# A change to a kernel

A Trainium2 kernel in raw Bass. Each change is traced through the code before it is run; then its result is given, and at the end why.

## The inputs

From the reference program:

~~~python
kernel_name = 'mk_vit_tower_d2_tok_img512_r4_47bc6d'
~~~

The reference program's inputs, by name, type and shape:

~~~text
x: float32 [128, 3, 176, 208]
L0_tok_W: float32 [128, 768]
L0_tok_b: float32 [128]
L0_tok_cls_token: float32 [1, 1, 128]
L0_tok_pos_emb: float32 [1, 144, 1]
L0_attn_ln_w: float32 [128]
L0_attn_ln_b: float32 [128]
L0_attn_in_proj_w: float32 [768, 128]
L0_attn_in_proj_b: float32 [768]
L0_attn_conv_w: float32 [256, 1, 4]
L0_attn_conv_b: float32 [256]
L0_attn_delta_w: float32 [256, 128]
L0_attn_delta_b: float32 [256]
L0_attn_state_mix: float32 [256]
L0_attn_skip_scale: float32 [256]
L0_attn_out_proj_w: float32 [128, 256]
L0_attn_out_proj_b: float32 [128]
L0_ffn_mr_w: float32 [3, 128, 128]
L0_ffn_mr_b: float32 [3, 128]
L0_ffn_mv_w: float32 [3, 128, 128]
L0_ffn_mv_b: float32 [3, 128]
L0_ffn_mv_alpha: float32 [3]
L0_ffn_gate_w: float32 [128, 8]
L0_ffn_gate_b: float32 [8]
L0_ffn_e_w1: float32 [8, 128, 512]
L0_ffn_e_b1: float32 [8, 512]
L0_ffn_e_w2: float32 [8, 512, 128]
L0_ffn_e_b2: float32 [8, 128]
L0_ffn_ln1_g: float32 [128]
L0_ffn_ln1_b: float32 [128]
L0_ffn_ln2_g: float32 [128]
L0_ffn_ln2_b: float32 [128]
L0_ffn_ln3_g: float32 [128]
L0_ffn_ln3_b: float32 [128]
L1_attn_w_qkv: float32 [128, 384]
L1_attn_b_qkv: float32 [384]
L1_attn_w_out: float32 [128, 128]
L1_attn_b_out: float32 [128]
L1_ffn_Wg: float32 [128, 16]
L1_ffn_bg: float32 [16]
L1_ffn_We: float32 [16, 128, 128]
L1_ffn_be: float32 [16, 128]
~~~

## The kernel

This version passes the check below. Parts that the changes do not touch are left out, as marked.

~~~python
from contextlib import ExitStack
import numpy as np
import concourse.bass as bass
from concourse import mybir
F32 = mybir.dt.float32
I32 = mybir.dt.int32
BF16 = mybir.dt.bfloat16
ALU = mybir.AluOpType
ACT = mybir.ActivationFunctionType
AX_X = mybir.AxisListType.X
D = 128
PATCH = 16
CHANNELS = 3
KC = CHANNELS * PATCH * PATCH // 128
GW, GH = 176 // PATCH, 208 // PATCH
NPATCH = GW * GH
S = NPATCH + 1
IMGS = 4
T = IMGS * S
T2 = T // 2
G = 96
NG = T // G
E = 8
# ... lines 24 to 32 left out
KW = 96
KPAD = 224
NWIN = (NQB + 1) // 2
# ... lines 36 to 98 left out
    return where, np.concatenate([np.asarray(v, np.float32) for v in parts.values()], axis=1)
def build(nc, images, a):
    tokens, REGION, NB = sizes(images)
    ITERS = images // (2 * IMGS)
# ... lines 103 to 106 left out
    with ExitStack() as ctx:
        def sem(name):
            return ctx.enter_context(nc.semaphore(name))
        def sems(name):
            return [sem(f"{name}{s}") for s in range(2)]
        def sb(name, shape, dt=F32, where=ctx):
            return where.enter_context(nc.sbuf_tensor(name, shape, dt))
# ... lines 114 to 117 left out
        P = [[ctx.enter_context(nc.psum_tensor(f"psum{s}{k}", [128, 2, 512], F32)) for k in range(2)]
             for s in range(2)]
        def pv(s, k):
            return P[s][k][:, :, 0:T2]
        def two(ap):
            return ap.rearrange("p (g n) -> p g n", g=2)
        def four(ap):
            return ap.rearrange("p (m n) -> p m n", m=IMGS)
# ... lines 126 to 133 left out
        def C(name):
            o, n = cw[name]
            return cst[:, o:o + n]
        def R(name):
            o, n = rw[name]
            return crow[:, o:o + n]
        def V(name, k=0):
            o, n = COLS[name]
            return col[:, o + k:o + k + 1]
# ... lines 143 to 145 left out
        slots = sb("slots", [G, ITERS * 4 * NG])
        weights = sb("weights", [G, ITERS * 4 * NG])
        out_rows = sb("out_rows", [G, ITERS * 4 * NG])
        chosen = sb("chosen", [G, E])
# ... lines 150 to 152 left out
        prep = sem("prep")
        prep_act = sem("prep_act")
        prep_pe = sem("prep_pe")
        consts_ready = sem("consts_ready")
# ... lines 157 to 162 stand in the diff
        def ln_pe(pe, s, src, k):
            for g in range(2):
                last = nc.tensor.matmul(P[s][1][:, g, 0:T2], C("center"), two(src)[:, g, :], start=True, stop=True)
            last.then_inc(centered[s], 1)
# ... lines 167 to 171 left out
        def ln_act_square(act, s, sq, k):
            act.wait_ge(centered[s], k + 1)
            nc.scalar.activation(two(sq), pv(s, 1), ACT.Square).then_inc(squared[s], 1)
        def ln_act_rstd(act, s, r, k, kr):
            act.wait_ge(variance[s], k + 1)
            nc.scalar.activation(two(r), pv(s, 0), ACT.Ln, bias=eps_col[:, 0:1]).then_inc(logvar[s], 1)
            act.wait_ge(logvar[s], kr + 1)
            nc.scalar.activation(r, r, ACT.Exp, scale=-0.5).then_inc(rstd[s], 1)
# ... lines 180 to 183 left out
        w_out = sb("w_out", [128, 2, D], F32, mem_a)
# ... lines 185 to 189 left out
        taps = sb("taps", [128, 8], F32, mem_a)
        conv_b = sb("conv_b", [128, 2], F32, mem_a)
        decay = sb("decay", [128, 2], F32, mem_a)
# ... lines 193 to 198 left out
        xin = pair("xin", [128, KC, IMGS * NPATCH])
        h0, sq, ra, rb = pair("h0", [128, T]), pair("sq", [128, T]), pair("ra", [128, T]), pair("rb", [128, T])
        xn1, xn2, res = pair("xn1", [128, T]), pair("xn2", [128, T]), pair("res", [128, T])
        unit = [[sb(f"unit{s}{u}", [128, T], F32, mem_a) for u in range(8)] for s in range(2)]
        zproj = [[sb(f"zproj{s}{c}", [128, T], F32, mem_a) for c in range(2)] for s in range(2)]
        pj = [[sb(f"pj{s}{c}", [128, IMGS, S + 3], F32, mem_a) for c in range(2)] for s in range(2)]
        acc = [[sb(f"acc{s}{c}", [128, T], F32, mem_a) for c in range(2)] for s in range(2)]
        h1, x2 = pair("h1", [128, T]), pair("x2", [128, T])
        pool2, pool4 = pair("pool2", [128, T // 2]), pair("pool4", [128, T // 4])
        rows = pair("rows", [G, NG, D])
        logit, lmask, cand = pair("logit", [G, NG, E]), pair("lmask", [G, NG, E]), pair("cand", [G, NG, E])
        pick1, pick2, picks = pair("pick1", [G, NG, E]), pair("pick2", [G, NG, E]), pair("picks", [G, NG, E])
        top1, top2, best = pair("top1", [G, NG]), pair("top2", [G, NG]), pair("best", [G, NG])
        wexp, wsum = pair("wexp", [G, NG]), pair("wsum", [G, NG])
# ... lines 213 to 223 stand in the diff
        mv_done, gelu_done = sems("mv_done"), sems("gelu_done")
        x2_stored, logits_done = sems("x2_stored"), sems("logits_done")
        turned, rows_ready, route_step = sems("turned"), sems("rows_ready"), sems("route_step")
        wexp_done, rank_done, slots_ready, scattered = (sems("wexp_done"), sems("rank_done"), sems("slots_ready"),
                                                        sems("scattered"))
# ... lines 229 to 240 stand in the diff
                src = a[src]
# ... lines 242 to 258 stand in the diff
        NLOADS = 10
        def a_prep_vector(v):
            n = [0]
            def step(ins):
                n[0] += 1
                ins.then_inc(prep, 1)
# ... lines 265 to 283 left out
                step(v.tensor_scalar(conv_b[:, c:c + 1], V("conv_b", c), V("skip", c), 2.0, ALU.mult, ALU.mult))
# ... lines 285 to 313 left out
        def a_prep_scalar(act):
            act.wait_ge(loaded, 16 * NLOADS)
            o, _ = COLS["state_mix"]
            nc.scalar.activation(decay[:], col[:, o:o + 2], ACT.Tanh, scale=0.5).then_inc(prep_act, 1)
            act.wait_ge(consts_ready, 1)
            nc.scalar.activation(alpha[:], alpha[:], ACT.Exp).then_inc(prep_act, 1)
        def a_prep_tensor(pe):
            pe.wait_ge(loaded, 16 * NLOADS)
            for u in range(8):
                last = nc.tensor.matmul(P[0][0][:, 0, u:u + 1], w_in[:, u, :], V("ln_b"), start=True, stop=True)
            last.then_inc(prep_pe, 1)
# ... lines 325 to 368 stand in the diff
                    for g in range(2):
                        dst = P[s][0][:, g, 0:T2]
                        nc.tensor.matmul(dst, w_mr[:, 0, :], two(x0[s][:])[:, g, :], start=True, stop=False)
                        nc.tensor.matmul(dst, w_mr[:, 1, :], two(pool2[s][:])[:, g, :].unsqueeze(2)
                                         .to_broadcast([128, T2 // 2, 2]), start=False, stop=False)
# ... lines 374 to 396 left out
                for s in range(2):
                    pe.wait_ge(ffn_step[s], FFN * i + 11)
                    for g in range(NG):
                        last = nc.tensor.matmul(P[s][0][0:G, 0, g * E:(g + 1) * E], x2[s][:, g * G:(g + 1) * G],
                                                w_gate[:], start=True, stop=True)
                    last.then_inc(logits_done[s], 1)
                    for g in range(NG):
# ... lines 404 to 428 stand in the diff
                    nc.scalar.activation(two(rb[s][:]), pv(s, 0), ACT.Ln, bias=eps_col[:, 1:2], scale=1.0 + EPS
                                         ).then_inc(logvar[s], 1)
                    act.wait_ge(logvar[s], RSA * i + 1)
# ... lines 432 to 437 stand in the diff
                        half = u not in DRIVE
                        ins = nc.scalar.activation(two(unit[s][u][:]), pv(s, u % 2), ACT.Tanh,
# ... lines 440 to 446 stand in the diff
                for n in (1, 2):
                    for s in range(2):
# ... lines 449 to 454 stand in the diff
                        nc.scalar.activation(two(view[s][k][:]), pv(s, k % 2), ACT.Gelu_apprx_tanh,
                                             bias=V("mv_b", k)).then_inc(gelu_done[s], 1)
                act.preload_act_table_set("natural_log_exp_and_others")
                for s in range(2):
                    ln_act_square(act, s, sq[s][:], LNA * i + 3)
                for s in range(2):
# ... lines 461 to 526 stand in the diff
                    v.tensor_tensor(two(x0[s][:]), pv(s, 1), two(ra[s][:]), ALU.mult).then_inc(ffn_step[s], 1)
                for s in range(2):
                    v.wait_ge(ffn_step[s], FFN * i + 1)
# ... lines 530 to 535 left out
                for s in range(2):
                    v.wait_ge(mr_done[s], i + 1)
                    v.scalar_tensor_tensor(out=two(pre[s][:]), in0=pv(s, 0), scalar=mr_bias[:, 0:1],
                                           in1=two(x0[s][:]), op0=ALU.add, op1=ALU.add).then_inc(ffn_step[s], 1)
# ... lines 540 to 543 left out
                for s in range(2):
                    v.wait_ge(ffn_step[s], FFN * i + 5)
                    v.tensor_scalar(x1[s][:], x1[s][:], V("ln1_b"), None, ALU.add).then_inc(ffn_step[s], 1)
                for k in range(3):
                    for s in range(2):
                        v.wait_ge(gelu_done[s], 3 * i + k + 1)
                        if k:
                            v.wait_ge(ffn_step[s], FFN * i + 6 + k)
                        v.scalar_tensor_tensor(out=pre[s][:], in0=view[s][k][:], scalar=alpha[:, k:k + 1],
                                               in1=(pre if k else x1)[s][:], op0=ALU.mult, op1=ALU.add
# ... lines 554 to 567 stand in the diff
            done = [[0, 0]]
            def both(make):
                n = done[0][0]
                for s in range(2):
                    if n:
                        v.wait_ge(route_step[s], ROUTE * i + n)
                    make(s).then_inc(route_step[s], 1)
                done[0][0] += 1
            for s in range(2):
                v.wait_ge(logits_done[s], i + 1)
                v.tensor_tensor(logit[s][:], P[s][0][0:G, 0, 0:NG * E].rearrange("p (g e) -> p g e", e=E),
                                RR("gate_b")[0:G, :].unsqueeze(1).to_broadcast([G, NG, E]), ALU.add
                                ).then_inc(route_step[s], 1)
            done[0][0] = 1
            for top, pick, src in ((top1, pick1, logit), (top2, pick2, lmask)):
# ... lines 583 to 586 left out
                both(lambda s: v.tensor_tensor(pick[s][:], cand[s][:], over_e(best[s][:]), ALU.is_equal))
                if top is top1:
                    both(lambda s: v.scalar_tensor_tensor(out=lmask[s][:], in0=pick1[s][:], scalar=-3e38,
                                                          in1=logit[s][:], op0=ALU.mult, op1=ALU.add))
# ... lines 591 to 596 stand in the diff
            def at(tile, s, choice):
                return tile[:, bass.DynSlice(i * 4 * NG + s * 2 * NG + choice * NG, NG)]
# ... lines 599 to 638 stand in the diff
                    for choice in range(2):
                        for g in range(NG):
                            n = choice * NG + g
                            pool.indirect_dma_start(
# ... lines 643 to 648 stand in the diff
        mem_b = ExitStack()
        WCOLS = FF + FC * D + FC + 1
        w_blk = pair("w_blk", [128, WCOLS], F32, mem_b)
# ... lines 652 to 665 left out
        w_landed, r_landed, block_stored = sems("w_landed"), sems("r_landed"), sems("block_stored")
        in_turned, xt_ready, hid_done, hid_ready = (sems("in_turned"), sems("xt_ready"), sems("hid_done"),
                                                    sems("hid_ready"))
        y_done, yt_ready, out_turned, rows_out_ready = (sems("y_done"), sems("yt_ready"), sems("out_turned"),
                                                        sems("rows_out_ready"))
# ... lines 671 to 673 left out
        def b_sync(sp):
            sp.wait_ge(table_ready, 1)
            for s in range(2):
                sp.wait_ge(scattered[s], 16 * 2 * NG * ITERS)
# ... lines 678 to 686 left out
            def load(n, s, k, first):
                if not first:
                    hold(sp, yt_ready[s], k)
                e = sp.value_load(table[0:1, bass.DynSlice(NB + n, 1)], min_val=0, max_val=E - 1)
                sp.dma_start(w_blk[s][:], a["w_exp"][bass.DynSlice(e * 128, 128), :]).then_inc(w_landed[s], 16)
                r = sp.value_load(table[0:1, bass.DynSlice(n, 1)], min_val=0, max_val=E * REGION)
                sp.dma_start(rows_in[s][:].rearrange("p c d -> p (c d)"),
                             expert_in[bass.DynSlice(r, BLK), :].rearrange("(p c) d -> p (c d)", c=CB)
                             ).then_inc(r_landed[s], 16)
# ... lines 696 to 709 left out
        def b_tensor(pe):
            pe.wait_ge(chosen_new, 2 * ITERS)
            for s in range(2):
                pe.wait_ge(rows_ready[s], 2 * ITERS)
                pe.wait_ge(slots_ready[s], ITERS)
            nc.tensor.matmul(YB[0][:, 0:E], C("ones")[0:G, :], chosen[:], start=True, stop=True).then_inc(count_done, 1)
# ... lines 716 to 773 left out
        def b_vector(v):
            n = [0]
            def chain(ins):
                n[0] += 1
                ins.then_inc(table_step, 1)
# ... lines 779 to 802 left out
            chain(v.tensor_tensor(shift[:], shift[:], R("first"), ALU.subtract))
# ... lines 804 to 867 left out
        h_landed, choice_step, gathered = sems("h_landed"), sems("choice_step"), sems("gathered")
        moe_done, trunk_step = sems("moe_done"), sems("trunk_step")
        qk_done, qk_ready = sems("qk_done"), sems("qk_ready")
        val_done, val_ready, qdiag_ready = sems("val_done"), sems("val_ready"), sems("qdiag_ready")
        scores_done, min_ready, ex_ready = sems("scores_done"), sems("min_ready"), sems("ex_ready")
        soft_step = sems("soft_step")
        ext_done, ext_ready, pv_done, own_ready = sems("ext_done"), sems("ext_ready"), sems("pv_done"), sems("own_ready")
        att_ready, proj_done = sems("att_ready"), sems("proj_done")
        bias_done = sem("bias_done")
        tail_step, router_pe, pick_step, pick_exp = (sems("tail_step"), sem("router_pe"), sem("pick_step"),
                                                     sem("pick_exp"))
        gate_ready, wsel_landed = sem("gate_ready"), sems("wsel_landed")
        last_done, out_step, out_stored = sems("last_done"), sems("out_step"), sems("out_stored")
# ... lines 881 to 887 left out
        PICK = 9
        ITEMS = [(u, s) for u in range(NU) for s in range(2)]
        def item(j):
# ... lines 891 to 898 stand in the diff
            tail(0)
            trunk(1)
            if ITERS > 2:
                with eng.Fori(1, ITERS - 1) as i:
# ... lines 903 to 907 left out
        def c_sync(sp):
            for dst, src in ((w_qkv, "w_qkv"), (w_att, "w_att"), (w_g, "w_g")):
                sp.dma_start(dst[:], a[src]).then_inc(loaded_c, 16)
            def load(n):
                for s in range(2):
                    sp.dma_start(h1c[s][:], h1_dram[:, a_range(n, s)]).then_inc(h_landed[s], 16)
                    sp.dma_start(x2c[s][:], x2_dram[:, a_range(n, s)]).then_inc(h_landed[s], 16)
# ... lines 915 to 938 left out
            for s in range(2):
                sp.wait_ge(out_stored[s], 16 * ITERS)
        def c_pool(pool):
            for s in range(2):
                pool.wait_ge(block_stored[s], 16 * (NB // 2))
            def gather(n, s, k):
                pool.indirect_dma_start(
                    out=ycho[s][:, k, :], out_offset=None, in_=expert_out[:, :],
# ... lines 947 to 952 stand in the diff
                    if u >= 2:
                        pool.wait_ge(scores_done[s], NU * i + u - 1)
                    pool.tensor_tensor(
                        qdiag[s][u % 2][:],
                        qs[s][:, u * UB * QB:(u + 1) * UB * QB].rearrange("p (b q) -> p b q", b=UB).unsqueeze(2)
                        .to_broadcast([128, UB, HEADS, QB]),
# ... lines 959 to 971 stand in the diff
                    gather(0, s, k)
            c_steps(pool, lambda n: None, attention, lambda i: None)
        def c_tensor(pe):
# ... lines 975 to 977 left out
            nc.tensor.matmul(P[1][1][:, 1, 0:1], w_att[:], V("v_b"), start=True, stop=True).then_inc(bias_done, 1)
            def moe(n, fresh):
                for s in range(2):
                    pe.wait_ge(gathered[s], 16 * 2 * NG * (n + 1))
                    pe.wait_ge(choice_step[s], 2 * n + 2)
                    if not fresh:
                        pe.wait_ge(logvar[s], RS0 + LNC * n)
                    for g in range(NG):
                        dst = P[s][0][:, g // 3, (g % 3) * G:(g % 3 + 1) * G]
# ... lines 987 to 990 left out
                    last.then_inc(moe_done[s], 1)
# ... lines 992 to 1032 left out
            def last_layer(q):
                pe.wait_ge(pick_step, PICK * (q + 1))
                nc.tensor.matmul(P[1][1][:, 0, 0:NI], C("ones")[0:NI, :], gdiag[:], start=True, stop=True
                                 ).then_inc(router_pe, 1)
                for s in range(2):
                    pe.wait_ge(wsel_landed[s], 16 * IMGS * (q + 1))
# ... lines 1039 to 1044 left out
            def attention(i, last, more):
                def scores(u, s):
                    pe.wait_ge(qdiag_ready[s], NU * i + u + 1)
                    if u == 1 and last:
                        pe.wait_ge(out_step[s], (IMGS + 1) * (i - 1) + IMGS)
# ... lines 1050 to 1052 left out
                    for b in range(UB):
                        n = u * UB + b
                        m, qb = n // NQB, n % NQB
                        done = nc.tensor.matmul(bank[:, b * KW:(b + 1) * KW],
# ... lines 1057 to 1059 left out
                    done.then_inc(scores_done[s], 1)
                def turn(u, s):
                    pe.wait_ge(soft_step[s], SOFT * (NU * i + u + 1))
                    for b in range(UB):
                        done = nc.tensor.transpose(P[s][0][0:KW, 1, b * 128:(b + 1) * 128], ex[s][u % 2][:, b, :],
                                                   C("ident"))
                    done.then_inc(ext_done[s], 1)
                def values(u, s):
# ... lines 1068 to 1071 left out
                    while b < UB:
# ... lines 1073 to 1075 left out
                        done = nc.tensor.matmul(P[s][1][:, 0, b * 128:(b + c) * 128], val[s][:, m * NWIN + j, :],
# ... lines 1077 to 1079 left out
                    done.then_inc(pv_done[s], 1)
# ... lines 1081 to 1094 left out
                for s in range(2):
                    pe.wait_ge(att_ready[s], NU * (i + 1))
                    for g in range(2):
                        done = nc.tensor.matmul(P[s][0][:, g, 0:T2], w_att[:], two(att[s][:])[:, g, :],
                                                start=True, stop=True)
                    done.then_inc(proj_done[s], 1)
# ... lines 1101 to 1113 left out
            for s in range(2):
                pe.wait_ge(tail_step[s], TAIL * ITERS)
            nc.tensor.matmul(P[0][0][0:NI, 0, 0:E2], means[:], w_g[:], start=True, stop=True).then_inc(router_pe, 1)
            last_layer(ITERS - 1)
        def c_scalar(act):
# ... lines 1119 to 1140 left out
            def attention(i, last, more):
                def exps(u, s):
                    act.wait_ge(min_ready[s], NU * i + u + 1)
                    for b in range(UB):
                        done = nc.scalar.activation(ex[s][u % 2][:, b, :], score_bank(u, s)[:, b * KW:(b + 1) * KW],
# ... lines 1146 to 1158 left out
            def pick(i):
# ... lines 1160 to 1171 left out
        def c_vector(v):
# ... lines 1173 to 1212 left out
            def gates(q):
                v.wait_ge(router_pe, 2 * q + 2)
                v.tensor_copy(gate_bc[:], P[1][1][:, 0, 0:NI]).then_inc(gate_ready, 1)
# ... lines 1216 to 1222 left out
            def residual(q, s):
                v.wait_ge(out_step[s], (IMGS + 1) * q + IMGS)
# ... lines 1225 to 1271 left out
            def tail(i):
# ... lines 1273 to 1276 left out
                for s in range(2):
                    v.wait_ge(rstd[s], RS0 + LNC * i + 3)
                    v.tensor_tensor(two(xm[s][:]), pv(s, 1), two(rc[s][:]), ALU.mult).then_inc(tail_step[s], 1)
# ... lines 1280 to 1301 left out
        def c_pick(v, i):
            done = [0]
            def step(ins):
                ins.then_inc(pick_step, 1)
                done[0] += 1
            def settle():
                v.wait_ge(pick_step, PICK * i + done[0])
# ... lines 1309 to 1354 left out
def kernel(**inputs):
# ... lines 1356 to 1360 left out
    def chunks(w, n):
        return w.reshape(n, 128)
    x = f["x"].reshape(steps, IMGS, CHANNELS, GW, PATCH, GH, PATCH).transpose(0, 2, 4, 6, 1, 3, 5)
    x = x.reshape(steps, KC, 128, IMGS * NPATCH).transpose(0, 2, 1, 3)
# ... lines 1365 to 1372 stand in the diff
        "conv_b": f["L0_attn_conv_b"].reshape(2, 128).T, "state_mix": f["L0_attn_state_mix"].reshape(2, 128).T,
        "skip": f["L0_attn_skip_scale"].reshape(2, 128).T, "out_b": f["L0_attn_out_proj_b"], "tok_b": f["L0_tok_b"],
        "cls": f["L0_tok_cls_token"], "mr_b": f["L0_ffn_mr_b"].T, "ln1_g": f["L0_ffn_ln1_g"],
        "ln1_b": f["L0_ffn_ln1_b"], "mv_b": f["L0_ffn_mv_b"].T, "ln2_g": f["L0_ffn_ln2_g"],
# ... lines 1377 to 1408 left out
~~~

## The check

Each version is built for the chip and then run in the instruction-level simulator with its race detector on. The run must end, and the outputs must be finite and agree with the reference within bounds. A version can fail by a data race, a semaphore race, a deadlock, NaN or inf, wrong values, a read of memory that it has not written, or a refusal by the build. The simulator fills memory that was never written with NaN and refuses most reads of bytes that still belong to an earlier tile. The race detector takes semaphore waits and drains, with what follows from them, as order. Queue order serves between TensorE's matmuls and transposes, except in the row-tile case below; on another engine it does not order a compute instruction's write after an earlier compute instruction's read, whatever the distance. It also counts as data races, when nothing orders them, two engines on one PSUM bank and 32-partition quadrant, reads included; two matmuls from different row tiles of one tiling mode into one bank and quadrant; and two Pool instructions in which different Q7 cores both read or both write the same 16 partitions, the cores being counted from each operand's start partition. A wait on an engine's compute instruction covers its earlier compute instructions. Most reads of SBUF or PSUM bytes last written under another tensor's name are refused, padding included.

## Change 1, to the kernel above

~~~diff
--- before.py
+++ after.py
@@ -157,6 +157,8 @@
         centered, squared, variance = sems("centered"), sems("squared"), sems("variance")
         logvar, rstd, normed = sems("logvar"), sems("rstd"), sems("normed")
         held = {"sync": sem("held_sync"), "pool": sem("held_pool")}
+        def first(n):
+            return isinstance(n, int) and n == 0
         def hold(eng, s, value):
             eng.wait_ge(s, value)
             eng.sem_inc(held["pool" if eng is nc.gpsimd else "sync"], 1)
@@ -213,11 +215,11 @@
         newly = pair("newly", [G, E])
         slot = pair("slot", [G, 2 * NG])
         slot_i = pair("slot_i", [G, 2 * NG], I32)
-        DELTA, DRIVE, PROJ, GATE = (0, 1), (2, 3), (4, 5), (6, 7)
+        PROJ, DELTA, DRIVE, GATE = (0, 3), (1, 4), (2, 5), (6, 7)
         x_landed, tok_done, embedded = sems("x_landed"), sems("tok_done"), sems("embedded")
         res_done = sems("res_done")
         unit_done, unit_act = sems("unit_done"), sems("unit_act")
-        delta_step = sems("delta_step")
+        delta_ready, drive_ready = sems("delta_ready"), sems("drive_ready")
         mix_step = sems("mix_step")
         out_done, h1_ready, h1_stored = sems("out_done"), sems("h1_ready"), sems("h1_stored")
         ffn_step, mr_done = sems("ffn_step"), sems("mr_done")
@@ -229,12 +231,18 @@
         chosen_new = sem("chosen_new")
         LNA = 4
         RSA = LNA + 1
-        MIX = 11
+        CONV, STATES = 5, IMGS + 2
+        MIX = 2 * (CONV + STATES)
         FFN = 11
         x0, x1, view = xn1, xn2, [[unit[s][u] for u in (0, 1, 2)] for s in range(2)]
         pre = rb
         def a_range(i, s):
             return bass.DynSlice((2 * i + s) * T, T)
+        def a_steps(eng, step):
+            step(0, True)
+            with eng.Fori(1, ITERS - 1) as i:
+                step(i, True)
+            step(ITERS - 1, False)
         def a_sync(sp):
             for dst, src in ((cst, "cst"), (crow, "crow"), (col, "col"), (row, "row"), (w_tok, "w_tok"),
                              (w_in, "w_in"), (w_out, "w_out"), (w_mr, "w_mr"), (w_mv, "w_mv"), (w_gate, "w_gate")):
@@ -242,17 +250,23 @@
                 if src.shape[0] == 1:
                     src = src.to_broadcast([128, src.shape[1]])
                 sp.dma_start(dst[:], src).then_inc(loaded, 16)
-            with sp.Fori(0, ITERS) as i:
-                for s in range(2):
-                    hold(sp, tok_done[s], i)
-                    sp.dma_start(xin[s][:], a["x"][bass.DynSlice(2 * i + s, 1)].rearrange("o p k n -> (o p) k n")
+            def load(n):
+                for s in range(2):
+                    if not first(n):
+                        hold(sp, tok_done[s], 2 * n)
+                    sp.dma_start(xin[s][:], a["x"][bass.DynSlice(2 * n + s, 1)].rearrange("o p k n -> (o p) k n")
                                  ).then_inc(x_landed[s], 16)
+            def step(i, more):
+                if more:
+                    load(i + 1)
                 for s in range(2):
                     hold(sp, h1_ready[s], i + 1)
                     sp.dma_start(h1_dram[:, a_range(i, s)], h1[s][:]).then_inc(h1_stored[s], 16)
                 for s in range(2):
                     hold(sp, ffn_step[s], FFN * i + 11)
                     sp.dma_start(x2_dram[:, a_range(i, s)], x2[s][:]).then_inc(x2_stored[s], 16)
+            load(0)
+            a_steps(sp, step)
             for s in range(2):
                 sp.wait_ge(h1_stored[s], 16 * ITERS)
                 sp.wait_ge(x2_stored[s], 16 * ITERS)
@@ -325,44 +339,71 @@
         def a_tensor(pe):
             a_prep_tensor(pe)
             pe.wait_ge(consts_ready, 2)
-            with pe.Fori(0, ITERS) as i:
-                for s in range(2):
-                    pe.wait_ge(x_landed[s], 16 * i + 16)
-                    pe.wait_ge(slots_ready[s], i)
+            def embed(n):
+                for s in range(2):
+                    pe.wait_ge(x_landed[s], 16 * n + 16)
+                    if not first(n):
+                        pe.wait_ge(unit_act[s], 8 * n - 1)
                     for g in range(2):
                         for k in range(KC):
                             last = nc.tensor.matmul(P[s][0][:, g, 0:2 * NPATCH], w_tok[:, k, :],
                                                     xin[s][:, k, g * 2 * NPATCH:(g + 1) * 2 * NPATCH],
                                                     start=(k == 0), stop=(k == KC - 1))
-                    last.then_inc(tok_done[s], 1)
+                        last.then_inc(tok_done[s], 1)
+            def ranks(i):
+                for s in range(2):
+                    pe.wait_ge(route_step[s], ROUTE * i + 13)
+                    pe.wait_ge(rows_ready[s], 2 * i + 2)
+                    if s or not first(i):
+                        pe.wait_ge(chosen_new, 2 * i + s)
+                    dst = P[s][1][0:G, 1, 0:NG * E].rearrange("p (g e) -> p g e", e=E)
+                    nc.tensor.matmul(dst, C("before")[0:G, :], picks[s][:], start=True, stop=False)
+                    for g in range(NG - 1):
+                        nc.tensor.matmul(dst[:, g + 1:NG, :], C("ones")[0:G, 0:G],
+                                         picks[s][:, g:g + 1, :].to_broadcast([G, NG - 1 - g, E]),
+                                         start=False, stop=False)
+                    nc.tensor.matmul(dst, C("ones")[0:G, 0:G], chosen[:].unsqueeze(1).to_broadcast([G, NG, E]),
+                                     start=False, stop=True).then_inc(rank_done[s], 1)
+            def step(i, more):
                 for s in range(2):
                     pe.wait_ge(embedded[s], 2 * i + 2)
-                    pe.wait_ge(rows_ready[s], 2 * i)
+                    if not first(i):
+                        pe.wait_ge(rows_ready[s], 2 * i)
                     ln_pe(pe, s, h0[s][:], LNA * i)
                 for s in range(2):
+                    if not first(i):
+                        pe.wait_ge(route_step[s], ROUTE * (i - 1) + 1)
                     ln_pe_var(pe, s, sq[s][:], LNA * i)
                 for u in range(8):
+                    if u == 1 and not first(i):
+                        ranks(i - 1)
                     for s in range(2):
                         if u == 0:
                             pe.wait_ge(normed[s], 2 * i + 2)
+                        if u == 1 and not first(i):
+                            pe.wait_ge(route_step[s], ROUTE * (i - 1) + 16)
                         if u >= 2:
                             pe.wait_ge(unit_act[s], 8 * i + u - 1)
                         for g in range(2):
                             last = nc.tensor.matmul(P[s][u % 2][:, g, 0:T2], w_in[:, u, :], two(xn2[s][:])[:, g, :],
                                                     start=True, stop=True)
                         last.then_inc(unit_done[s], 1)
-                for s in range(2):
-                    pe.wait_ge(mix_step[s], 2 * MIX * (i + 1))
+                if more:
+                    embed(i + 1)
+                for s in range(2):
+                    pe.wait_ge(mix_step[s], MIX * (i + 1))
                     pe.wait_ge(unit_act[s], 8 * i + 8)
                     for g in range(2):
                         for c in range(2):
-                            last = nc.tensor.matmul(P[s][0][:, g, 0:T2], w_out[:, c, :], two(acc[s][c][:])[:, g, :],
+                            last = nc.tensor.matmul(P[s][1][:, g, 0:T2], w_out[:, c, :], two(acc[s][c][:])[:, g, :],
                                                     start=(c == 0), stop=(c == 1))
                     last.then_inc(out_done[s], 1)
                 for s in range(2):
                     pe.wait_ge(h1_ready[s], i + 1)
                     ln_pe(pe, s, h1[s][:], LNA * i + 1)
                 for s in range(2):
+                    if more:
+                        pe.wait_ge(embedded[s], 2 * i + 4)
                     ln_pe_var(pe, s, sq[s][:], LNA * i + 1)
                 for s in range(2):
                     pe.wait_ge(ffn_step[s], FFN * i + 3)
@@ -404,25 +445,23 @@
                         last = nc.tensor.transpose(P[s][1][0:G, g // 4, (g % 4) * 128:(g % 4 + 1) * 128],
                                                    x2[s][:, g * G:(g + 1) * G], C("ident"))
                     last.then_inc(turned[s], 1)
-                for s in range(2):
-                    pe.wait_ge(route_step[s], ROUTE * i + 13)
-                    pe.wait_ge(chosen_new, 2 * i + s)
-                    dst = P[s][0][0:G, 1, 0:NG * E].rearrange("p (g e) -> p g e", e=E)
-                    nc.tensor.matmul(dst, C("before")[0:G, :], picks[s][:], start=True, stop=False)
-                    for g in range(NG - 1):
-                        nc.tensor.matmul(dst[:, g + 1:NG, :], C("ones")[0:G, 0:G],
-                                         picks[s][:, g:g + 1, :].to_broadcast([G, NG - 1 - g, E]),
-                                         start=False, stop=False)
-                    nc.tensor.matmul(dst, C("ones")[0:G, 0:G], chosen[:].unsqueeze(1).to_broadcast([G, NG, E]),
-                                     start=False, stop=True).then_inc(rank_done[s], 1)
+            embed(0)
+            a_steps(pe, step)
+            ranks(ITERS - 1)
         ROUTE = 25
         def a_scalar(act):
             a_prep_scalar(act)
             act.wait_ge(consts_ready, 2)
             act.preload_act_table_set("natural_log_exp_and_others")
-            with act.Fori(0, ITERS) as i:
+            def second_weight(i):
+                for s in range(2):
+                    act.wait_ge(route_step[s], ROUTE * i + 14)
+                    nc.scalar.activation(wexp[s][:], wexp[s][:], ACT.Exp).then_inc(wexp_done[s], 1)
+            def step(i, more):
                 for s in range(2):
                     ln_act_square(act, s, sq[s][:], LNA * i)
+                if not first(i):
+                    second_weight(i - 1)
                 for s in range(2):
                     act.wait_ge(variance[s], LNA * i + 1)
                     nc.scalar.activation(two(ra[s][:]), pv(s, 0), ACT.Ln, bias=eps_col[:, 0:1]).then_inc(logvar[s], 1)
@@ -432,6 +471,7 @@
                     nc.scalar.activation(ra[s][:], ra[s][:], ACT.Exp, scale=-0.5).then_inc(rstd[s], 1)
                     act.wait_ge(logvar[s], RSA * i + 2)
                     nc.scalar.activation(rb[s][:], rb[s][:], ACT.Exp, scale=-0.5).then_inc(rstd[s], 1)
+                act.preload_act_table_set("gelu_apprx_tanh_and_others")
                 for u in range(8):
                     for s in range(2):
                         act.wait_ge(unit_done[s], 8 * i + u + 1)
@@ -440,7 +480,7 @@
                                                    bias=(in_half if half else in_bias)[:, u:u + 1],
                                                    scale=0.5 if half else 1.0)
                         if u in PROJ:
-                            ins = nc.scalar.activation(two(zproj[s][u - PROJ[0]][:]), pv(s, u % 2), ACT.Identity,
+                            ins = nc.scalar.activation(two(zproj[s][PROJ.index(u)][:]), pv(s, u % 2), ACT.Identity,
                                                        bias=in_bias[:, u:u + 1])
                         ins.then_inc(unit_act[s], 1)
                 act.preload_act_table_set("natural_log_exp_and_others")
@@ -449,6 +489,7 @@
                         ln_act_square(act, s, sq[s][:], LNA * i + n)
                     for s in range(2):
                         ln_act_rstd(act, s, ra[s][:], LNA * i + n, RSA * i + n + 1)
+                act.preload_act_table_set("gelu_apprx_tanh_and_others")
                 for k in range(3):
                     for s in range(2):
                         act.wait_ge(mv_done[s], 3 * i + k + 1)
@@ -461,66 +502,85 @@
                     ln_act_rstd(act, s, ra[s][:], LNA * i + 3, RSA * i + 4)
                 for s in range(2):
                     act.wait_ge(turned[s], i + 1)
-                    act.wait_ge(scattered[s], 16 * 2 * NG * i)
+                    if not first(i):
+                        act.wait_ge(scattered[s], 16 * 2 * NG * i)
                     for b, (g0, g1) in enumerate(((0, 4), (4, NG))):
                         nc.scalar.activation(rows[s][:, g0:g1, :].rearrange("p g d -> p (g d)"),
                                              P[s][1][0:G, b, 0:(g1 - g0) * 128], ACT.Copy).then_inc(rows_ready[s], 1)
-                for s in range(2):
-                    act.wait_ge(route_step[s], ROUTE * i + 14)
-                    nc.scalar.activation(wexp[s][:], wexp[s][:], ACT.Exp).then_inc(wexp_done[s], 1)
+            a_steps(act, step)
+            second_weight(ITERS - 1)
         def a_vector(v):
             a_prep_vector(v)
-            with v.Fori(0, ITERS) as i:
-                for s in range(2):
-                    v.wait_ge(tok_done[s], i + 1)
+            def embedding(n):
+                for s in range(2):
+                    if not first(n):
+                        v.wait_ge(res_done[s], n)
                     for g in range(2):
+                        v.wait_ge(tok_done[s], 2 * n + g + 1)
                         v.tensor_tensor(four(h0[s][:])[:, 2 * g:2 * g + 2, 1:S],
                                         P[s][0][:, g, 0:2 * NPATCH].rearrange("p (m n) -> p m n", m=2),
                                         posb[:, 1:S].unsqueeze(1).to_broadcast([128, 2, NPATCH]),
                                         ALU.add).then_inc(embedded[s], 1)
+            def conv(i, c):
+                k = MIX * i + CONV * c
+                for s in range(2):
+                    v.wait_ge(unit_act[s], 8 * i + PROJ[c] + 1)
+                    v.scalar_tensor_tensor(out=pj[s][c][:, :, 3:], in0=four(unit[s][PROJ[c]][:]), scalar=1.0,
+                                           in1=four(zproj[s][c][:]), op0=ALU.add, op1=ALU.mult
+                                           ).then_inc(mix_step[s], 1)
+                for s in range(2):
+                    v.wait_ge(mix_step[s], k + 1)
+                    v.tensor_scalar(four(acc[s][c][:]), pj[s][c][:, :, 3:], taps[:, 4 * c + 3:4 * c + 4],
+                                    conv_b[:, c:c + 1], ALU.mult, ALU.add).then_inc(mix_step[s], 1)
+                for s in range(2):
+                    v.wait_ge(unit_act[s], 8 * i + DELTA[c] + 1)
+                    v.tensor_scalar(unit[s][DELTA[c]][:], unit[s][DELTA[c]][:], 1.0, 2e-4, ALU.add, ALU.max
+                                    ).then_inc(delta_ready[s], 1)
+                for n, tap in enumerate((2, 1, 0)):
+                    for s in range(2):
+                        v.wait_ge(mix_step[s], k + 2 + n)
+                        v.scalar_tensor_tensor(out=four(acc[s][c][:]), in0=pj[s][c][:, :, tap:tap + S],
+                                               scalar=taps[:, 4 * c + tap:4 * c + tap + 1],
+                                               in1=four(acc[s][c][:]), op0=ALU.mult, op1=ALU.add
+                                               ).then_inc(mix_step[s], 1)
+            def states(i, c):
+                k = MIX * i + 2 * CONV + STATES * c
+                for s in range(2):
+                    v.wait_ge(drive_ready[s], 2 * i + c + 1)
+                    for m in range(IMGS):
+                        v.tensor_tensor_scan(four(unit[s][DRIVE[c]][:])[:, m, :],
+                                             decay[:, c:c + 1].to_broadcast([128, S]),
+                                             four(unit[s][DELTA[c]][:])[:, m, :], 0.0, ALU.mult, ALU.add
+                                             ).then_inc(mix_step[s], 1)
+                for s in range(2):
+                    v.wait_ge(mix_step[s], k + IMGS)
+                    v.tensor_tensor(acc[s][c][:], acc[s][c][:], unit[s][DRIVE[c]][:], ALU.add
+                                    ).then_inc(mix_step[s], 1)
+                for s in range(2):
+                    v.wait_ge(mix_step[s], k + IMGS + 1)
+                    v.wait_ge(unit_act[s], 8 * i + GATE[c] + 1)
+                    v.scalar_tensor_tensor(out=acc[s][c][:], in0=unit[s][GATE[c]][:], scalar=1.0,
+                                           in1=acc[s][c][:], op0=ALU.add, op1=ALU.mult).then_inc(mix_step[s], 1)
+            def step(i, more):
                 for s in range(2):
                     v.wait_ge(rstd[s], RSA * i + 1)
                     v.tensor_tensor(two(xn1[s][:]), pv(s, 1), two(ra[s][:]), ALU.mult).then_inc(normed[s], 1)
                     v.wait_ge(rstd[s], RSA * i + 2)
                     v.tensor_tensor(two(xn2[s][:]), pv(s, 1), two(rb[s][:]), ALU.mult).then_inc(normed[s], 1)
-                for c in range(2):
-                    for s in range(2):
-                        v.wait_ge(unit_act[s], 8 * i + PROJ[c] + 1)
-                        v.scalar_tensor_tensor(out=pj[s][c][:, :, 3:], in0=four(unit[s][PROJ[c]][:]), scalar=1.0,
-                                               in1=four(zproj[s][c][:]), op0=ALU.add, op1=ALU.mult
-                                               ).then_inc(mix_step[s], 1)
-                    for s in range(2):
-                        v.wait_ge(mix_step[s], MIX * (2 * i + c) + 1)
-                        v.tensor_scalar(four(acc[s][c][:]), pj[s][c][:, :, 3:], taps[:, 4 * c + 3:4 * c + 4],
-                                        conv_b[:, c:c + 1], ALU.mult, ALU.add).then_inc(mix_step[s], 1)
-                    for n, tap in enumerate((2, 1, 0)):
-                        for s in range(2):
-                            v.wait_ge(mix_step[s], MIX * (2 * i + c) + 2 + n)
-                            v.scalar_tensor_tensor(out=four(acc[s][c][:]), in0=pj[s][c][:, :, tap:tap + S],
-                                                   scalar=taps[:, 4 * c + tap:4 * c + tap + 1],
-                                                   in1=four(acc[s][c][:]), op0=ALU.mult, op1=ALU.add
-                                                   ).then_inc(mix_step[s], 1)
-                    for s in range(2):
-                        v.wait_ge(delta_step[s], 4 * i + 2 * c + 2)
-                        for m in range(IMGS):
-                            v.tensor_tensor_scan(four(unit[s][DRIVE[c]][:])[:, m, :],
-                                                 decay[:, c:c + 1].to_broadcast([128, S]),
-                                                 four(unit[s][DELTA[c]][:])[:, m, :], 0.0, ALU.mult, ALU.add
-                                                 ).then_inc(mix_step[s], 1)
-                    for s in range(2):
-                        v.wait_ge(mix_step[s], MIX * (2 * i + c) + 5 + IMGS)
-                        v.tensor_tensor(acc[s][c][:], acc[s][c][:], unit[s][DRIVE[c]][:], ALU.add
-                                        ).then_inc(mix_step[s], 1)
-                    for s in range(2):
-                        v.wait_ge(mix_step[s], MIX * (2 * i + c) + 6 + IMGS)
-                        v.wait_ge(unit_act[s], 8 * i + GATE[c] + 1)
-                        v.scalar_tensor_tensor(out=acc[s][c][:], in0=unit[s][GATE[c]][:], scalar=1.0,
-                                               in1=acc[s][c][:], op0=ALU.add, op1=ALU.mult).then_inc(mix_step[s], 1)
+                if not first(i):
+                    a_route_rows(v, i - 1)
+                conv(i, 0)
+                conv(i, 1)
+                states(i, 0)
+                if more:
+                    embedding(i + 1)
+                states(i, 1)
                 for s in range(2):
                     v.wait_ge(out_done[s], i + 1)
                     v.wait_ge(res_done[s], i + 1)
-                    v.wait_ge(h1_stored[s], 16 * i)
-                    v.scalar_tensor_tensor(out=two(h1[s][:]), in0=pv(s, 0), scalar=V("out_b"), in1=two(res[s][:]),
+                    if not first(i):
+                        v.wait_ge(h1_stored[s], 16 * i)
+                    v.scalar_tensor_tensor(out=two(h1[s][:]), in0=pv(s, 1), scalar=V("out_b"), in1=two(res[s][:]),
                                            op0=ALU.add, op1=ALU.add).then_inc(h1_ready[s], 1)
                 for s in range(2):
                     v.wait_ge(rstd[s], RSA * i + 3)
@@ -554,14 +614,18 @@
                                                ).then_inc(ffn_step[s], 1)
                 for s in range(2):
                     v.wait_ge(rstd[s], RSA * i + 5)
-                    v.wait_ge(x2_stored[s], 16 * i)
+                    if not first(i):
+                        v.wait_ge(x2_stored[s], 16 * i)
                     v.scalar_tensor_tensor(out=two(x2[s][:]), in0=pv(s, 1), scalar=V("ln2_g"), in1=two(ra[s][:]),
                                            op0=ALU.mult, op1=ALU.mult).then_inc(ffn_step[s], 1)
                 for s in range(2):
                     v.wait_ge(ffn_step[s], FFN * i + 10)
                     v.tensor_scalar(x2[s][:], x2[s][:], V("ln2_b"), None, ALU.add).then_inc(ffn_step[s], 1)
-                a_route(v, i)
-        def a_route(v, i):
+                a_route_top(v, i)
+            embedding(0)
+            a_steps(v, step)
+            a_route_rows(v, ITERS - 1)
+        def a_route_top(v, i):
             def over_e(ap):
                 return ap.unsqueeze(2).to_broadcast([G, NG, E])
             rev = R("rev")[0:G, :].unsqueeze(1).to_broadcast([G, NG, E])
@@ -591,6 +655,33 @@
             both(lambda s: v.tensor_tensor(picks[s][:], pick1[s][:], pick2[s][:], ALU.add))
             both(lambda s: v.tensor_tensor(wexp[s][:], top2[s][:], top1[s][:], ALU.subtract))
             both(lambda s: v.tensor_reduce(newly[s][:], picks[s][:].rearrange("p g e -> p e g"), AX_X, ALU.add))
+            assert done[0][0] == 15
+        def a_route_rows(v, i):
+            done = [15]
+            def both(make):
+                for s in range(2):
+                    v.wait_ge(route_step[s], ROUTE * i + done[0])
+                    make(s).then_inc(route_step[s], 1)
+                done[0] += 1
+            for s in range(2):
+                v.wait_ge(rank_done[s], i + 1)
+                v.wait_ge(route_step[s], ROUTE * i + 15)
+                if s or not first(i):
+                    v.wait_ge(chosen_new, 2 * i + s)
+                v.tensor_tensor(chosen[:], chosen[:], newly[s][:], ALU.add).then_inc(chosen_new, 1)
+                v.tensor_tensor(cand[s][:], P[s][1][0:G, 1, 0:NG * E].rearrange("p (g e) -> p g e", e=E),
+                                R("first")[0:G, :].unsqueeze(1).to_broadcast([G, NG, E]), ALU.add
+                                ).then_inc(route_step[s], 1)
+            done[0] = 16
+            for choice, pick in ((0, pick1), (1, pick2)):
+                both(lambda s: v.tensor_tensor(logit[s][:], cand[s][:], pick[s][:], ALU.mult))
+                both(lambda s: v.tensor_reduce(slot[s][:, choice * NG:(choice + 1) * NG], logit[s][:], AX_X,
+                                               ALU.add))
+            both(lambda s: v.tensor_copy(slots[:, bass.DynSlice(i * 4 * NG + s * 2 * NG, 2 * NG)], slot[s][:]))
+            for s in range(2):
+                if not first(i):
+                    v.wait_ge(scattered[s], 16 * 2 * NG * i)
+                v.tensor_copy(slot_i[s][:], slot[s][:]).then_inc(slots_ready[s], 1)
             for s in range(2):
                 v.wait_ge(wexp_done[s], i + 1)
             both(lambda s: v.tensor_scalar(wsum[s][:], wexp[s][:], 1.0, None, ALU.add))
@@ -599,40 +690,9 @@
             both(lambda s: v.reciprocal(wsum[s][:], wsum[s][:]))
             both(lambda s: v.tensor_copy(at(weights, s, 0), wsum[s][:]))
             both(lambda s: v.tensor_tensor(at(weights, s, 1), wexp[s][:], wsum[s][:], ALU.mult))
-            for s in range(2):
-                v.wait_ge(rank_done[s], i + 1)
-                v.wait_ge(chosen_new, 2 * i + s)
-                v.wait_ge(route_step[s], ROUTE * i + 19)
-                v.tensor_tensor(chosen[:], chosen[:], newly[s][:], ALU.add).then_inc(chosen_new, 1)
-                v.tensor_tensor(cand[s][:], P[s][0][0:G, 1, 0:NG * E].rearrange("p (g e) -> p g e", e=E),
-                                R("first")[0:G, :].unsqueeze(1).to_broadcast([G, NG, E]), ALU.add
-                                ).then_inc(route_step[s], 1)
-            done[0][0] = 20
-            for choice, pick in ((0, pick1), (1, pick2)):
-                both(lambda s: v.tensor_tensor(logit[s][:], cand[s][:], pick[s][:], ALU.mult))
-                both(lambda s: v.tensor_reduce(slot[s][:, choice * NG:(choice + 1) * NG], logit[s][:], AX_X,
-                                               ALU.add))
-            both(lambda s: v.tensor_copy(slots[:, bass.DynSlice(i * 4 * NG + s * 2 * NG, 2 * NG)], slot[s][:]))
-            assert done[0][0] == ROUTE
-            for s in range(2):
-                v.wait_ge(scattered[s], 16 * 2 * NG * i)
-                v.tensor_copy(slot_i[s][:], slot[s][:]).then_inc(slots_ready[s], 1)
+            assert done[0] == ROUTE
         def a_pool(pool):
-            with pool.Fori(0, ITERS) as i:
-                for s in range(2):
-                    pool.wait_ge(embedded[s], 2 * i + 2)
-                    pool.wait_ge(normed[s], 2 * i + 1)
-                    pool.tensor_tensor(res[s][:], h0[s][:], xn1[s][:], ALU.add).then_inc(res_done[s], 1)
-                for c in range(2):
-                    for s in range(2):
-                        hold(pool, unit_act[s], 8 * i + DELTA[c] + 1)
-                        pool.tensor_scalar(unit[s][DELTA[c]][:], unit[s][DELTA[c]][:], 1.0, 2e-4, ALU.add, ALU.max
-                                           ).then_inc(delta_step[s], 1)
-                    for s in range(2):
-                        pool.wait_ge(unit_act[s], 8 * i + DRIVE[c] + 1)
-                        pool.wait_ge(delta_step[s], 4 * i + 2 * c + 1)
-                        pool.tensor_tensor(unit[s][DELTA[c]][:], unit[s][DELTA[c]][:], unit[s][DRIVE[c]][:], ALU.mult
-                                           ).then_inc(delta_step[s], 1)
+            def scatter(i):
                 for s in range(2):
                     hold(pool, rows_ready[s], 2 * i + 2)
                     hold(pool, slots_ready[s], i + 1)
@@ -643,6 +703,21 @@
                                 out=expert_in[:, :],
                                 out_offset=bass.IndirectOffsetOnAxis(ap=slot_i[s][:, n:n + 1], axis=0),
                                 in_=rows[s][:, g, :], in_offset=None).then_inc(scattered[s], 16)
+            def step(i, more):
+                for s in range(2):
+                    pool.wait_ge(embedded[s], 2 * i + 2)
+                    pool.wait_ge(normed[s], 2 * i + 1)
+                    pool.tensor_tensor(res[s][:], h0[s][:], xn1[s][:], ALU.add).then_inc(res_done[s], 1)
+                for c in range(2):
+                    for s in range(2):
+                        pool.wait_ge(delta_ready[s], 2 * i + c + 1)
+                        pool.wait_ge(unit_act[s], 8 * i + DRIVE[c] + 1)
+                        pool.tensor_tensor(unit[s][DELTA[c]][:], unit[s][DELTA[c]][:], unit[s][DRIVE[c]][:], ALU.mult
+                                           ).then_inc(drive_ready[s], 1)
+                if not first(i):
+                    scatter(i - 1)
+            a_steps(pool, step)
+            scatter(ITERS - 1)
             for s in range(2):
                 pool.wait_ge(scattered[s], 16 * 2 * NG * ITERS)
         mem_a.close()
@@ -891,8 +966,6 @@
             return ITEMS[j] if 0 <= j < len(ITEMS) else None
         def score_bank(u, s):
             return (P[s][0][:, 0, 0:UB * KW], P[s][1][:, 1, 0:UB * KW])[u % 2]
-        def first(n):
-            return isinstance(n, int) and n == 0
         def c_steps(eng, trunk, attention, tail):
             trunk(0)
             attention(0, last=False, more=True)
@@ -947,6 +1020,12 @@
                     in_offset=bass.IndirectOffsetOnAxis(ap=place[s][:, k:k + 1], axis=0)).then_inc(gathered[s], 16)
             def attention(i, last, more):
                 todo = [(s, k) for s in range(2) for k in range(2 * NG)] if more else []
+                def fetch(which):
+                    for s, k in which:
+                        if k == 0:
+                            hold(pool, choice_step[s], 2 * i + 3)
+                            hold(pool, moe_done[s], i + 1)
+                        gather(i + 1, s, k)
                 for u, s in ITEMS:
                     if u == 0:
                         pool.wait_ge(qk_ready[s], 2 * i + 1)
@@ -959,13 +1038,9 @@
                         C("head_rows").unsqueeze(1).unsqueeze(3).to_broadcast([128, UB, HEADS, QB]),
                         ALU.mult).then_inc(qdiag_ready[s], 1)
                     if u >= 3:
-                        for s2, k in todo[:2]:
-                            if k == 0:
-                                hold(pool, choice_step[s2], 2 * i + 3)
-                                hold(pool, moe_done[s2], i + 1)
-                            gather(i + 1, s2, k)
-                        todo = todo[2:]
-                assert not todo
+                        fetch(todo[:1])
+                        todo = todo[1:]
+                fetch(todo)
             for s in range(2):
                 pool.wait_ge(choice_step[s], 1)
                 for k in range(2 * NG):
@@ -1365,8 +1440,8 @@
     w_tok = f["L0_tok_W"].reshape(D, PATCH, PATCH, CHANNELS).transpose(3, 1, 2, 0).reshape(KC, 128, D).transpose(1, 0, 2)
     in_w, in_b = f["L0_attn_in_proj_w"].reshape(6, 128, D), f["L0_attn_in_proj_b"].reshape(6, 128)
     de_w, de_b = f["L0_attn_delta_w"].reshape(2, 128, D), f["L0_attn_delta_b"].reshape(2, 128)
-    order_w = np.stack([de_w[0], de_w[1], in_w[4], in_w[5], in_w[0], in_w[1], in_w[2], in_w[3]])
-    order_b = np.stack([de_b[0], de_b[1], in_b[4], in_b[5], in_b[0], in_b[1], in_b[2], in_b[3]])
+    order_w = np.stack([in_w[0], de_w[0], in_w[4], in_w[1], de_w[1], in_w[5], in_w[2], in_w[3]])
+    order_b = np.stack([in_b[0], de_b[0], in_b[4], in_b[1], de_b[1], in_b[5], in_b[2], in_b[3]])
     conv_w = f["L0_attn_conv_w"].reshape(2, 128, 4).transpose(1, 0, 2).reshape(128, 8)
     parts = {
         "ln_w": f["L0_attn_ln_w"], "ln_b": f["L0_attn_ln_b"], "in_b": order_b.T, "conv_w": conv_w,
~~~

### Trace

1. The diff, in order.
- `first(n)` is moved up; it is true only for the Python integer 0.
- `PROJ, DELTA, DRIVE, GATE` become (0,3), (1,4), (2,5), (6,7), and the host weight order changes to match. `delta_step` becomes `delta_ready` and `drive_ready`.
- `MIX` is 22 per iteration. `a_steps` peels the first and last trips.
- Sync: `load(n)` runs one trip ahead on `xin`; `tok_done` now counts 2 per trip.
- PE: `embed(i+1)` goes to `P[s][0]`, the output projection to `P[s][1]`, and `ranks(i-1)` to bank 1 of `P[s][1]`.
- ACT: `second_weight` is delayed one trip, with added gelu preloads.
- DVE: `embedding`, `conv`, `states`, and routing split into `a_route_top` and `a_route_rows`.
- Pool: the delta clamp leaves for DVE and the scatter is delayed. In phase c, gathers go one per item and the rest afterwards.

2. Sizes: NPATCH = 11·13 = 143, S = 144, T = 576, NG = 6. The input list gives 128 images, so ITERS = 128/8 = 16 and `Fori(1, 15)` is non-empty. The setup lines are not printed.

3. Unit order. Host stack: in0, de0, in4, in1, de1, in5, in2, in3. PROJ takes 0 and 3 (in0, in1), DELTA 1 and 4, DRIVE 2 and 5 (in4, in5), GATE 6 and 7 (in2, in3). `PROJ.index(u)` gives 0 and 1, where `u - PROJ[0]` would have given 3. Closed, as far as the printed preparation shows.

4. `mix_step` by hand, per s: conv 0 makes 1..5, conv 1 makes 6..10, states 0 makes 11..16, states 1 makes 17..22. Conv 1 has k = 5 and waits 6, 7, 8, 9. States 0 has k = 10 and waits 14 after four scans, then 15. States 1 waits 20, 21. PE waits `MIX * (i + 1)` = 22. All agree.

5. Does anything race on the delta buffers? DVE waits `unit_act` 8i+DELTA+1, clamps in place and increments `delta_ready`. Pool waits that value (2i+c+1) and the drive unit, multiplies and increments `drive_ready`. The scan writes DRIVE, which Pool has just read, after `v.wait_ge(drive_ready[s], 2 * i + c + 1)`. Later Gelu writes to units 0..2 follow `mv_done`, which descends from h1 and so from all the mixing. Closed.

6. Token load. `load(i+1)` waits `tok_done` 2i+2, which is both increments of `embed(i)`. For trip 0, `load(0)` has no wait and `load(1)` waits 2. The last trip loads nothing. `embed(i+1)` waits `x_landed` 16(i+2). Could Sync be stuck before that load? Its preceding stores need only trip i-1 results, and `embed(i)` lies in PE trip i-1. No cycle.

7. PSUM `P[s][0]`. `embed(i+1)` waits `unit_act` 8(i+1)-1 = 8i+7, so units 0..6 are read; unit 7 uses `P[s][1]`. The per-g increment lets DVE read bank 0 while PE writes bank 1, a different bank. The next writer is `ln_pe_var`, which waits `embedded` 2i+4. In the last trip no embed exists and `unit_act` 8i+8 covers it. The logits read by DVE are protected at the next trip by `route_step` 25(i-1)+1. Closed.

8. PSUM `P[s][1]`. The projection waits `unit_act` 8i+8, so unit 7 was read. DVE reads `pv(s, 1)` into h1, and `ln_pe` waits `h1_ready`. `ranks(i-1)` starts after unit 0 has waited `normed` 2i+2 for both s, so the centred values have been consumed. Unit 1 then waits 25(i-1)+16, the increment of the `cand` read. After the last trip `ranks(ITERS - 1)` waits `rows_ready` 2 * ITERS, so ACT's reads are over. Closed.

9. `h0` overwrite. `embedding(i+1)` waits `res_done` i+1, Pool's read. PE's centre matmul was finished before ACT could supply the `rstd` that DVE waited on. Pool's next `res` write waits `normed` 2i+1, later than the h1 read in DVE's stream. Closed.

10. Routing counts. The top half ends at 15, asserted. Cand 16, four operations to 20, slots copy 21, wsum 22, reciprocal 23, two weights 24 and 25. `second_weight` waits 14, the subtraction. The `ranks` wait of 13 is `picks`. In register trip 1, `first(i - 1)` is false and the waits have value 0; these pass at once.

11. Does the delayed half deadlock? In trip i DVE makes `normed`, then waits `rank_done` i. PE reaches `ranks(i-1)` after unit 0, needing only `normed`, 13 and `chosen_new`. ACT does the second weight before the Ln, needing only 14 of the previous trip. For s = 1 PE waits `chosen_new` 2(i-1)+1, made by DVE's s = 0 turn. No cycle.

12. Scatter. Each trip adds 12·16 = 192 per s. `slot_i` for trip n is rewritten after 192n; `rows` for trip i after 192i, which is all scatters through i-1, issued by Pool in trip i before ACT's rewrite. Each wait equals every DMA issued so far, so no partial count can fill it; the Trainium skill's DMA page warns of precisely that sharing. Closed.

13. Reused routing buffers. `wexp` is last read at step 25, then written at step 14 of the next top half. `both` waits at least ROUTE·i+1 before that, on a later DVE instruction, so the read is covered. `logit` and `pick` reads are covered by waits 21 and later. `picks` is covered by `rank_done`.

14. ACT buffers without the former end-of-trip wait: `ra` was read by DVE for x2. ACT still waits `turned`, which PE makes after `ffn_step` 11, later than that read. `rb` (`pre`) is older still. Closed.

15. Activation tables. The preload before the tanh units names the gelu set. The Trainium skill's ScalarE page warns that a missing function gives smooth wrong results, but says the compiler back end puts a load before activations that need one. It does not list Tanh in that set. The printed lines cannot settle this; a small risk remains.

16. Phase boundary. `slots_ready` now precedes steps 22 to 25, where it was last before. `b_tensor` waits it and writes only PSUM; the last routing PSUM read is step 16, covered. Sync's SBUF loads wait `table_ready`, a later DVE product. Could the first DVE writes of phase b fall on `wexp` or `wsum` after only `count_done`? The first chain lines and their tiles are left out, so no fault is shown; later `table_step` waits cover all earlier reads. A residual risk stays.

17. Phase c gathers. `todo` has 24 entries; one goes per item from u = 3 and `fetch(todo)` issues the remainder. The k = 0 holds stay ahead of each s. `gathered` still totals 192 per s and trip. The remainder follows every `qdiag` of the trip, so attention does not wait on it. Closed.

18. Weighing: no printed line gives a fault. The riskiest access is `ranks(i-1)` in bank 1 of `P[s][1]` amid the unit matmuls, closed by `pe.wait_ge(route_step[s], ROUTE * (i - 1) + 16)` and the `normed` wait. The unseen start of `b_vector` and the table set hold back certainty. The forecast is a pass.

Verdict before the run: it passes the check (chance of passing: 77 in 100).

### Result

The version passed the check.

## Why change 1 passed

A near version failed with a data race:

~~~text
PsumBankConflict: PSUM bank conflict (core 0): PE WRITE(psum01) and the earlier Activation READ(psum01) both use PSUM bank 3, partitions 0-31, and nothing orders them: the earlier instruction is Activation instruction #958 and engine PE is only synchronized with Activation instructions through #956.
Prior Instruction I-2063 : ACT Activation out=[dt.float32@rows0_set+512:[[768, 96], [1, 256]]] in=[dt.float32@psum01_set+512:[[1024, 96], [1, 256]], 0, 1, 0] func=ActivationFunctionType.Copy  update:S[rows_ready0]++1
[cut]
~~~

From that version to this one:

~~~diff
--- before.py
+++ after.py
@@ -354,4 +354,5 @@
                 for s in range(2):
                     pe.wait_ge(route_step[s], ROUTE * i + 13)
+                    pe.wait_ge(rows_ready[s], 2 * i + 2)
                     if s or not first(i):
                         pe.wait_ge(chosen_new, 2 * i + s)
@@ -665,4 +666,5 @@
             for s in range(2):
                 v.wait_ge(rank_done[s], i + 1)
+                v.wait_ge(route_step[s], ROUTE * i + 15)
                 if s or not first(i):
                     v.wait_ge(chosen_new, 2 * i + s)
~~~

The easiest place to break was the last call, `ranks(ITERS - 1)`. The rank matmuls moved from `P[s][0]` to bank 1 of `P[s][1]`. ACT's second `rows` copy reads that same bank, for groups 4 and 5.

Inside the trips, `pe.wait_ge(rows_ready[s], 2 * i)` before `ln_pe` already covers both copies of trip i-1. After `a_steps(pe, step)` no such wait follows. Waits on `route_step` 13 and `chosen_new` are on Vector increments and say nothing of ACT's copies. The added `pe.wait_ge(rows_ready[s], 2 * i + 2)` closes it, since each trip makes two increments per s.

The near version lacked that line. Its message names PE's write to psum01, bank 3, against Activation #958, the copy at psum01+512, with PE synchronized only through #956. That this was the tail call is likely, read from the code. The rule is the check's, and the Trainium skill's PSUM page states the same bank and quadrant rule.

The second differing line, `v.wait_ge(route_step[s], ROUTE * i + 15)`, orders the read of `newly` after its write at step 15. In the trips `rank_done` already implies this, because PE's unit 0 waits `normed`. In the tail, for s = 0, it follows only step 13; for s = 1 PE's wait on `chosen_new` already covers it. That fault alone is not run.

On a chip. No chip run of this version is shown, and a pass in the simulator leaves that open.

The trace in hindsight. Step 8 decided it: it names `ranks(ITERS - 1)` and its `rows_ready` wait of 2 * ITERS, the line the near version lacked. It did not say that the trips are covered anyway.

No step tests `newly` against the wait of 15, so that risk was left unexamined.

Step 9 is false: "Pool's next `res` write waits `normed` 2i+1". With `embedding(i+1)` in hand, the next write is in trip i+1 and waits 2i+3; 2i+1 is trip i's own first increment.

Step 11 says that `ranks(i-1)` needs only `normed`, 13 and `chosen_new`. It also waits `rows_ready` 2i, which PE has already waited before `ln_pe`, so the conclusion holds.

Steps 15 and 16 rested on the table set's contents and on left-out phase b lines. The pass settles the phase b doubt of step 16, for the simulator only.

To carry over. When a stage is delayed by one trip and its PSUM output moves to another bank, check the peeled final call separately: waits that the loop body supplies before that stage are missing there, for the bank's last reader and for same-engine operands alike.
